# A change to a kernel

A Trainium2 kernel in raw Bass. Each change is traced through the code before it is run; then its result is given, and at the end why.

## The inputs

From the reference program:

~~~python
kernel_name = 'mk_decoder_postln_d1_seqx_r4_542f23'
~~~

The reference program's inputs, by name, type and shape:

~~~text
x: float32 [8, 512, 256]
ctx_1024: float32 [8, 512, 256]
L0_attn_Wqkv: float32 [256, 768]
L0_attn_Wout: float32 [256, 256]
L0_xattn_w_q: float32 [256, 256]
L0_xattn_b_q: float32 [256]
L0_xattn_w_k: float32 [256, 256]
L0_xattn_b_k: float32 [256]
L0_xattn_w_v: float32 [256, 256]
L0_xattn_b_v: float32 [256]
L0_xattn_w_o: float32 [256, 256]
L0_xattn_b_o: float32 [256]
L0_ffn_gate_w: float32 [8, 256]
L0_ffn_we_gate: float32 [8, 256, 256]
L0_ffn_we_up: float32 [8, 256, 256]
L0_ffn_we_down: float32 [8, 256, 256]
L0_ffn_ws_gate: float32 [512, 256]
L0_ffn_ws_up: float32 [512, 256]
L0_ffn_ws_down: float32 [256, 512]
~~~

## The kernel

This version passes the check below. Parts that the changes do not touch are left out, as marked.

~~~python
import concourse.bass as bass
from concourse import mybir
from contextlib import ExitStack
from dataclasses import dataclass, field
import numpy as np
F32 = mybir.dt.float32
F32R = mybir.dt.float32r
ALU = mybir.AluOpType
ACT = mybir.ActivationFunctionType
AX = mybir.AxisListType
P = 128
B, T, D = 8, 512, 256
H, HD = 16, 16
TT = T // P
FC = D // P
HG = 4
NG = H // HG
HM = H // FC
NSC, RING = 3, 4
# ... lines 20 to 25 left out
NMAX = H * TT
# ... lines 27 to 33 left out
FIRST, SECOND = 0, 1
SELF, CROSS = 0, 1
LAG = 2
TASKS = {
# ... lines 38 to 80 left out
AHEAD = 3
GATE = B + 3
# ... lines 83 to 90 left out
SPLIT = ("q", "k", "ck", "cq", "xt", "nt0", "nt1", "nm0", "nm1", "x", "c")
def exists(b):
    return not isinstance(b, int) or 0 <= b < B
def shifted(table, k):
    return {s: [(kind, n, k + off) for kind, n, off in table[s] if exists(k + off)] for s in table}
@dataclass
class Half:
# ... lines 98 to 122 left out
    def ring_users(self):
        users = []
        for s in range(STEPS):
            turn = self.maxima(s)
# ... lines 127 to 133 left out
    def owners(self):
# ... lines 135 to 148 left out
    return kind in PER and kind not in ("x", "c")
def job_at(kind):
    return NM_AT if kind in ("nm0", "nm1") else JOB_AT
# ... lines 152 to 158 left out
        before = (CROSS, b - 3) if exists(b - 3) else (SELF, b - 1)
    else:
        before = (SELF, b + LAG) if exists(b + LAG) else (CROSS, b - 1)
# ... lines 162 to 168 left out
def first(k, before=None):
# ... lines 170 to 173 left out
def second(k, before=None):
# ... lines 175 to 193 left out
def behind_loop():
# ... lines 195 to 204 left out
    post = Half("post", shifted(TASKS[FIRST], B + 2), last, None, None, c7, c6, c7, result={14: B - 1})
    return [seventh, fifth, sixth, last, post]
def upto(kind, b, n):
    return b * PER[kind] + n + 1
def upto_x1b(b):
    return b * (TT + 1) + TT
def wait_alone(eng, s, value, met, least):
    value = value if isinstance(value, int) else eng.snap(eng.to_reg(value))
    eng.wait_ge(met, least)
    eng.wait_ge(s, value)
# ... lines 215 to 222 stand in the diff
            return ctx.enter_context(nc.sbuf_tensor(name, shape, dt))
        def sem(name):
            return ctx.enter_context(nc.semaphore(name))
        stage = sb("stage", [P, FC, SLOTS, T], F32R)
        nf = sb("nf", [P, 2, FC, T], F32R)
        ot = sb("ot", [P, NG, T])
# ... lines 229 to 258 left out
        one = sb("one", [P, 1])
# ... lines 260 to 270 left out
        lo_done = {k: sem(f"{k}_lo") if k in ("q", "k", "x", "c") else read[k] for k in SPLIT}
# ... lines 272 to 276 left out
        smax_done, max_done, st_done, exp_done, pv_done, oev_done = (
# ... lines 278 to 311 left out
        def _(sp):
# ... lines 313 to 327 left out
            def stack(inst, before, g):
# ... lines 329 to 331 left out
                if before:
                    free = before[1] * NMAX + 4 * TT * (g + 1)
                    free = free if isinstance(free, int) else sp.snap(sp.to_reg(free))
# ... lines 335 to 432 left out
        def _(pool):
# ... lines 434 to 447 left out
            def split_lo(kind, b, n, out, value, high):
                pool.wait_ge(hi_done[kind], upto(kind, b, n))
                nc.gpsimd.tensor_tensor(out, value, high.bitcast(F32), ALU.subtract).then_inc(lo_done[kind], 1)
# ... lines 451 to 506 left out
        def _(act):
# ... lines 508 to 524 left out
            def split_hi(kind, b, n, out, value, bias=None):
                if kind in job_done and kind not in ("q", "k"):
                    act.wait_ge(job_done[kind], upto(kind, b, n))
                if bias is None:
                    ins = nc.scalar.activation(out, value, ACT.Copy)
                else:
                    ins = nc.scalar.activation(out, value, ACT.Identity, bias=bias)
                ins.then_inc(hi_done[kind], 1)
# ... lines 533 to 550 left out
            def task(kind, n, b, slot):
# ... lines 552 to 559 left out
                if kind in ("v", "cv"):
                    a = SELF if kind == "v" else CROSS
                    room = values_room((a, b))
                    held = b - 2 if isinstance(b, int) and room != 2 and values_room((a, b - 1)) == 2 else b - 1
# ... lines 564 to 620 left out
            def half(h):
                if h.name == "own0":
                    act.wait_ge(w_ready, 3)
                for s in range(STEPS):
                    if h.name == "second" and isinstance(h.k, int) and h.k == -1:
# ... lines 626 to 631 left out
                            share_of_stack(0)
                        if s == 7:
# ... lines 634 to 639 stand in the diff
                    for j in range(HG):
                        if j == NM_AT + 1:
                            for kind, n, b in h.table.get(s, []):
                                if kind in ("nm0", "nm1"):
                                    rows_hi(kind, n, b, h.slots[kind, n], h.cur, h.prv)
                        if h.cur:
# ... lines 646 to 652 left out
                            nc.scalar.activation(prob[:, s % 2, j, :], ps_sc[:, score_bank(h.cur, HG * s + j), :],
                                                 ACT.Exp, scale=HD ** -0.5).then_inc(exp_done[a], 1)
                    if s == 0 and h.tail:
                        head_outputs(h.tail, h.older, NG - 1)
# ... lines 657 to 664 stand in the diff
            def weights_lo(of, at):
                dve.wait_ge(w_hi, at)
                nc.vector.tensor_tensor(w[:, LO, :, of], staged_self[:, :, of], w[:, HI, :, of].bitcast(F32),
                                        ALU.subtract).then_inc(w_ready, 1)
            weights_lo(QK, 2)
            def split_lo(kind, b, n, out, high, value, bias=None):
                dve.wait_ge(hi_done[kind], upto(kind, b, n))
                if bias is None:
                    ins = nc.vector.tensor_tensor(out, value, high.bitcast(F32), ALU.subtract)
                else:
                    ins = nc.vector.scalar_tensor_tensor(out=out, in0=value, scalar=bias, in1=high.bitcast(F32),
                                                         op0=ALU.add, op1=ALU.subtract)
                ins.then_inc(read[kind], 1)
# ... lines 678 to 689 left out
            def task(kind, n, b, slot):
# ... lines 691 to 749 left out
                if kind in ("w0", "w1"):
# ... lines 751 to 763 left out
                    nc.vector.tensor_tensor(res[:, at, :], bank(slot).rearrange("p (t n) -> p t n", t=2),
                                            (x1c if a else xin)[:, at, :], ALU.add).then_inc(read[kind], 1)
# ... lines 766 to 771 left out
            def half(h):
                slots = h.slots
                for s in range(STEPS):
                    turn = h.maxima(s)
# ... lines 776 to 783 left out
                    for j in range(HG):
                        if j == NM_AT + 1:
                            for kind, n, b in h.table.get(s, []):
                                if kind in ("nm0", "nm1"):
                                    task(kind, n, b, slots[kind, n])
                        if turn:
# ... lines 790 to 795 stand in the diff
            pe.wait_ge(consts, 6)
            pe.wait_ge(w_hi, 1)
            def products(out, pairs):
                parts = [(a, b) for a, b in ((HI, HI), (HI, LO), (LO, HI))]
                for n, (l, r) in enumerate(pairs):
                    for k, (a, b) in enumerate(parts):
                        ins = nc.tensor.matmul(out, l(a), r(b), start=(n == 0 and k == 0),
                                               stop=(n == len(pairs) - 1 and k == len(parts) - 1))
                return ins
            def free(user):
                if user and user[0] == "max":
                    (a, b), n = user[1:]
                    pe.wait_ge(max_done[a], b * NMAX + n + 1)
                elif user:
                    kind, n, b = user
                    pe.wait_ge(read[kind], upto(kind, b, n))
# ... lines 812 to 823 left out
            def turn(n, slot, src):
                for t in range(TT):
                    ins = nc.tensor.transpose(bank(slot)[:, P * t:P * t + P], src[:, t, P * n:P * n + P], ident[:, :])
                return ins
# ... lines 828 to 870 left out
            def scores(inst, before, s, j):
                (a, b), g, c = inst, s // TT, s % TT
                h, n = HG * g + j, HG * s + j
                if n >= NSC:
                    pe.wait_ge(exp_done[a], b * NMAX + n - NSC + 1)
                elif before:
                    m = max(m for m in range(NMAX) if score_bank(before, m) == score_bank(inst, n))
                    pe.wait_ge(exp_done[before[0]], before[1] * NMAX + m + 1)
                if c == 0 and j == 0:
                    pe.wait_ge(mrow_in[a][g % 2], b * 128 + (g // 2) * 64 + 64)
                rows = slice(SIDE * (h % 2), SIDE * (h % 2) + NPROD + 2)
                nc.tensor.matmul(ps_sc[:, score_bank(inst, n), :], qk[rows, 1, h // 2, P * c:P * c + P], qk[rows, 0, h // 2, :],
                                 start=True, stop=True).then_inc(st_done[a], 1)
            def head_outputs(inst, before, s):
                (a, b), g, c = inst, s // TT, s % TT
                pe.wait_ge(exp_done[a], b * NMAX + HG * s + HG)
# ... lines 887 to 889 left out
                if c == 0:
                    if g:
                        pe.wait_ge(oev_done[a], b * NG + g)
                    elif before:
                        pe.wait_ge(oev_done[before[0]], before[1] * NG + NG)
                for j in range(HG):
                    ins = nc.tensor.matmul(ps_out[32 * j:32 * j + 32, :], va[:, values_room(inst), c, HG * g + j, :],
                                           prob[:, s % 2, j, :], start=(c == 0), stop=(c == TT - 1),
                                           tile_position=(0, 32 * j))
# ... lines 899 to 918 stand in the diff
                    pe.wait_ge(consts, 10)
                if h.name == "own2":
                    pe.wait_ge(consts, 11)
                owners, slots = (h.before.owners() if h.before else [None] * RING), h.slots
# ... lines 923 to 927 left out
                for s in range(STEPS):
                    turn = h.maxima(s)
                    for j in range(HG):
# ... lines 931 to 935 left out
                        if h.cur:
                            scores(h.cur, h.prv, s, j)
                        if turn:
                            inst, n = turn[j]
                            scores_max(inst, n, take(("max", inst, n), ("max", inst[0], n)))
                        for kind, n, b in h.table.get(s, []):
# ... lines 942 to 954 stand in the diff
EXPERTS = list(range(NE, NE + NSHARED)) + list(range(NE))
NX = len(EXPERTS)
I = 256
IC = I // P
CAP = -(-5 * B * T * 2 // (4 * NE))
PLACES = NE * CAP
CH = 256
CT = CH // P
NCH = CAP // CH
# ... lines 964 to 968 left out
ROUTE_STEPS = 29
SELECTED = 16
CHOSEN = 19
TOKENS = B * T
ROW_W, ROW_N = D, D + NE
ROW = D + 2 * NE
PICKS = 3
KEPT = NCH
HELD = 4
EARLY = 2
# ... lines 979 to 999 stand in the diff
        def sem(name):
            return ctx.enter_context(nc.semaphore(name))
        w1 = sb("we1", [P, 2, 3, FC, I], F32R)
        before = sb("before", [P, P], BF16)
# ... lines 1004 to 1009 left out
        sg = sb("sg", [P, 2, T])
        h = sb("h", [P, 2, T])
        hf = sb("hf", [P, 2, 2, IC, T], F32R)
        ym = sb("ym", [P, MARGIN, TT, D])
        st6 = sb("st62", [P, 2, TT, 6])
# ... lines 1015 to 1027 stand in the diff
        extra = sb("extra", [P, CT, 1])
        dest = sb("dest", [P, KEPT, CT], U32)
        ys = sb("ys", [P, NCH, CT, D])
# ... lines 1031 to 1034 left out
        ps_gu, ps_dn, ps_t = banks
        logits = ps_t[:, 1, 0:TT * NE].rearrange("p (t e) -> p t e", t=TT)
        counts = ps_t[:, 1, P:P + (TT + 1) * NE].rearrange("p (t e) -> p t e", e=NE)
        w_in = [sem("w_in0"), sem("w_in1")]
# ... lines 1039 to 1046 stand in the diff
        sums_out = [sem(f"sums_out{q}") for q in range(MARGIN)]
        scattered = [sem(f"scattered{q}") for q in range(HELD)]
        xs_in = [sem(f"xs_in{c}") for c in range(NCH)]
        picked = sem("picked")
        added = [sem(f"added{c}") for c in range(NCH)]
        even_in = [sem(f"even_in{s}") for s in range(3)]
        last_done, total_done, moments_done, rstd_done, norm_done = (
            sem("last_done"), sem("total_done"), sem("moments_done"), sem("rstd2d"), sem("norm_done"))
        out_done = sem("out_done")
        TURNS, NJ = (B - AHEAD) * FC, len(JOBS)
        PER_BLOCK = 16 * 2 * TT
        block = ctx.enter_context(nc.Block())
        def after(eng, s, value):
            if not (isinstance(value, int) and value <= 0):
                eng.wait_ge(s, value)
        def by_pairs(eng, count, body, unit=1):
# ... lines 1063 to 1101 left out
        def _(sp):
            def load_block(i):
                sp.dma_start(xin[:, i % HELD, :, 0:D], odd_rows[i]).then_inc(x_in[i % HELD], 16)
            def load_weights(n, expert):
                sp.dma_start(wraw[:, n % 2, :, :, :], w_moe[expert]).then_inc(w_in[n % 2], 16)
# ... lines 1107 to 1111 left out
            load_weights(2, EXPERTS[2])
            for i in range(B):
                if i + HELD < B:
                    sp.wait_ge(scattered[i % HELD], PER_BLOCK * (i // HELD + 1))
                    if i + HELD == B - 1:
                        sp.wait_ge(x2_out, B * 16)
# ... lines 1118 to 1132 stand in the diff
                    if is_chunk(g - 1):
                        wait_alone(sp, picked, PICKS * g, x_in[0], 16)
                        wait_alone(sp, xt_done, TURNS + g, x_in[0], 16)
                    load_chunk(g + NCH - 1, (j - 1) % NCH)
                e = 2 * kk + j // NCH
                if j % NCH == 3 and (not isinstance(e, int) or 1 <= e < NE - 3):
                    wait_alone(sp, w_lo, e + 2 + NSHARED, x_in[0], 16)
# ... lines 1140 to 1143 left out
            for c in range(NCH):
                sp.wait_ge(added[c], 16 * CT * (NE - 1))
            sp.wait_ge(dn_done, of_chunk(CHUNKS - NCH - 1))
            for n in range(6):
                load_even(n)
            for c in range(NCH):
                sp.wait_ge(added[c], 16 * CT * NE)
# ... lines 1151 to 1161 left out
        def _(pool):
# ... lines 1163 to 1183 left out
            def add(kk, j):
# ... lines 1185 to 1219 left out
            for pair in range(2):
# ... lines 1221 to 1224 left out
                nc.gpsimd.tensor_tensor(rstd[:, q, at, :], mv[:, q, at, 1:2], eps[:, at, :], ALU.add).then_inc(last_done, 1)
                nc.gpsimd.tensor_tensor(shift[:, q, at, :], mv[:, q, at, 0:1], mone[:, at, :], ALU.mult).then_inc(last_done, 1)
# ... lines 1227 to 1229 left out
                nc.gpsimd.tensor_tensor(shift[:, q, at, :], shift[:, q, at, :], rstd[:, q, at, :], ALU.mult).then_inc(last_done, 1)
        @block.scalar
        def _(act):
            def split_hi(at, par, loaded):
                act.wait_ge(w_in[par], 16 * (loaded - 1 + par))
                nc.scalar.activation(weights[at][:, HI, :, :, :].rearrange("p a f i -> p (a f i)"),
                                     wraw[:, par, :, :, :].rearrange("p a f i -> p (a f i)"),
                                     ACT.Copy).then_inc(w_hi, 1)
            def x_hi(i, f):
                act.wait_ge(xt_done, (i - AHEAD) * FC + f + 1)
                nc.scalar.activation(xf[:, i, HI, f, :], ps_t[:, 0, :], ACT.Copy).then_inc(xhi_done, 1)
            def table(function, i):
# ... lines 1242 to 1248 stand in the diff
                    act.wait_ge(h_done, of_chunk(CHUNKS - 2 + c))
                elif j:
                    act.wait_ge(h_done, of_job(j - 1, c))
                nc.scalar.activation(sg[:, c, :], ps_gu[:, 2 * c, :], ACT.Silu).then_inc(silu_done, 1)
            def h_hi(j, c):
                act.wait_ge(h_done, of_job(j, c))
                if c == 0:
                    if j in (LATE, LATE + 1):
                        act.wait_ge(dn_done, of_chunk(CHUNKS - 2 + j - LATE))
                    elif j >= 2:
                        act.wait_ge(dn_done, of_job(j - 2, 1))
                nc.scalar.activation(hf[:, j % 2, HI, c, :], h[:, c, :], ACT.Copy).then_inc(hhi_done, 1)
            def keep(j):
                for pair in range(2):
                    act.wait_ge(dn_done, of_job(j, pair))
                    if j >= B + MARGIN:
                        act.wait_ge(total_done, 2 * (j - MARGIN - B) + pair + 1)
                    if pair == 0 and MARGIN <= j < B + MARGIN:
                        act.wait_ge(sums_out[j % MARGIN], 16 * (j // MARGIN))
                    nc.scalar.activation(ym[:, j % MARGIN, 2 * pair:2 * pair + 2, :].rearrange("p t d -> p (t d)"),
                                         ps_dn[:, pair, :], ACT.Copy).then_inc(ym_done, 1)
            def keep_logits(i):
                act.wait_ge(products_done, i + 1)
                if i:
# ... lines 1273 to 1283 stand in the diff
                if i:
                    h_hi(i, 0)
                gate(i, 1)
                if i + 1 < B:
                    keep_logits(i + 1)
# ... lines 1289 to 1307 stand in the diff
                    act.wait_ge(gu_done, gu_of_chunk(g - 2, 1))
                else:
                    act.wait_ge(gu_done, gu_of_job(LATE - 2 + g, 3))
                nc.scalar.activation(xf[:, B - 2 + p, HI, :, 0:CH], ps_t[:, p, :].rearrange("p (f t) -> p f t", f=FC),
                                     ACT.Copy).then_inc(xhi_done, 1)
# ... lines 1313 to 1319 left out
            def chunk(kk, j):
# ... lines 1321 to 1325 left out
                act.wait_ge(gu_done, gu_of_chunk(g, 0))
                act.wait_ge(h_done, of_chunk(g - 2))
                nc.scalar.activation(sg[:, p, :], ps_gu[:, 2 * p, :], ACT.Silu).then_inc(silu_done, 1)
# ... lines 1329 to 1331 left out
                else:
                    act.wait_ge(dn_done, of_job(LATE - 2 + g, 1))
                nc.scalar.activation(hf[:, p, HI, :, 0:CH], h[:, p, :].rearrange("p (c t) -> p c t", c=IC),
                                     ACT.Copy).then_inc(hhi_done, 1)
# ... lines 1336 to 1341 left out
            keep(LATE - 1)
            by_pairs(act, CHUNKS, chunk, NCH)
            def norm(n):
                act.wait_ge(rstd_done, 4 * n + 4)
                for t in range(TT):
# ... lines 1347 to 1353 stand in the diff
                    if j == LATE and c == 0:
                        weigh(CHUNKS - 1, 1, NCH - 1, NE - 1)
                    if c == 1 and LATE < j:
# ... lines 1357 to 1362 stand in the diff
                    act.wait_ge(last_done, 2 * t + 4)
                nc.scalar.activation(total(B - 1)[:, t, :], total(B - 1)[:, t, :], ACT.Identity, scale=rstd[:, (B - 1) % 2, t, :],
                                     bias=shift[:, (B - 1) % 2, t, :]).then_inc(norm_done, 1)
        @block.vector
        def _(dve):
            nc.vector.memset(sel[:, TT, :], 0.0).then_inc(w_lo, 1)
            nc.vector.memset(carry[:, :, :], 0.0).then_inc(ready, 2)
            def split_lo(at, par, n):
                dve.wait_ge(w_hi, n)
                nc.vector.tensor_tensor(weights[at][:, LO, :, :, :].rearrange("p a f i -> p (a f i)"),
                                        wraw[:, par, :, :, :].rearrange("p a f i -> p (a f i)"),
                                        weights[at][:, HI, :, :, :].rearrange("p a f i -> p (a f i)").bitcast(F32),
                                        ALU.subtract).then_inc(w_lo, 1)
            def x_lo(i, f):
                dve.wait_ge(xhi_done, (i - AHEAD) * FC + f + 1)
                nc.vector.tensor_tensor(xf[:, i, LO, f, :], ps_t[:, 0, :], xf[:, i, HI, f, :].bitcast(F32),
                                        ALU.subtract).then_inc(xlo_done, 1)
            dve.wait_ge(ready, 2)
            v = nc.vector
            mx, total_e, inv, top1, j1, top2, j2, den = (r4[:, k, :, :] for k in range(8))
# ... lines 1383 to 1434 stand in the diff
                step(v.tensor_tensor(prod[:, :, :, :].rearrange("p c t e -> p c (t e)"),
                                     choice[:, :, :, :].rearrange("p c t e -> p c (t e)"),
                                     pos.rearrange("p t e -> p (t e)").unsqueeze(1).to_broadcast([P, 2, TT * NE]),
                                     ALU.mult))
                step(v.tensor_reduce(place2[:, :, :].rearrange("p c t -> p (c t)"),
                                     prod[:, :, :, :].rearrange("p c t e -> p (c t) e"), axis=AX.X, op=ALU.add))
# ... lines 1441 to 1447 left out
            def product(j, c):
                dve.wait_ge(silu_done, of_job(j, c))
                dve.wait_ge(gu_done, gu_of_job(j, 2 * c + 1))
                if j == LATE:
                    dve.wait_ge(hlo_done, of_chunk(CHUNKS - 2 + c))
                elif j:
                    dve.wait_ge(hlo_done, of_job(j - 1, c))
                nc.vector.tensor_tensor(h[:, c, :], ps_gu[:, 2 * c + 1, :], sg[:, c, :], ALU.mult).then_inc(h_done, 1)
            def h_lo(j, c):
# ... lines 1457 to 1466 stand in the diff
                    product(0, 1)
                if AHEAD <= i + 1 < B:
                    x_lo(i + 1, 1)
                h_lo(i, 0)
                if i == 0:
                    h_lo(0, 1)
                take_counts(i)
                place(i)
# ... lines 1475 to 1488 stand in the diff
                if is_chunk(g - 1):
                    dve.wait_ge(picked, PICKS * g)
                number_of = xs[:, c, :, ROW_N:ROW_N + 1]
                nc.vector.scalar_tensor_tensor(out=extra[:, :, :], in0=number_of, scalar=0.0, in1=spare[:, c, :, :],
                                               op0=ALU.is_equal, op1=ALU.mult).then_inc(picked, 1)
                nc.vector.tensor_copy(cw[:, c, :, :], xs[:, c, :, bass.ds(ROW_W + e, 1)]).then_inc(picked, 1)
                dve.wait_ge(picked, PICKS * g + 1)
                nc.vector.scalar_tensor_tensor(out=dest[:, c, :].unsqueeze(2), in0=number_of, scalar=float(TOKENS),
                                               in1=extra[:, :, :], op0=ALU.add, op1=ALU.add).then_inc(picked, 1)
            def chunk_lo(g, p):
                dve.wait_ge(xhi_done, TURNS + g + 1)
                x_part = xf[:, B - 2 + p, :, :, 0:CH]
                nc.vector.tensor_tensor(x_part[:, LO, :, :], ps_t[:, p, :].rearrange("p (f t) -> p f t", f=FC),
                                        x_part[:, HI, :, :].bitcast(F32), ALU.subtract).then_inc(xlo_done, 1)
            def chunk(kk, j):
# ... lines 1504 to 1508 left out
                dve.wait_ge(gu_done, gu_of_chunk(g, 1))
                dve.wait_ge(hlo_done, of_chunk(g - 2))
                nc.vector.tensor_tensor(h[:, p, :], ps_gu[:, 2 * p + 1, :], sg[:, p, :], ALU.mult).then_inc(h_done, 1)
# ... lines 1512 to 1533 left out
            def moments(n):
                q = n % 2
                if n < EARLY:
                    sum_in(dve, n)
                else:
                    add_kept(n)
                for t in range(TT):
                    if n >= EARLY and t % 2 == 0:
                        dve.wait_ge(total_done, 2 * n + t // 2 + 1)
                    stats(n, t)
                if n >= 2:
                    dve.wait_ge(norm_done, TT * (n - 1))
                for t in range(TT):
                    dve.wait_ge(moments_done, 2 * TT * n + TT + t)
                    nc.vector.bn_aggr(mv[:, q, t, :], st6[:, q, t, :]).then_inc(moments_done, 1)
            def last_moments():
# ... lines 1550 to 1552 left out
                for pair in range(2):
# ... lines 1554 to 1556 left out
                    nc.vector.tensor_tensor(mine, ps_dn[:, pair, :], mine, ALU.add).then_inc(total_done, 1)
                    dve.wait_ge(total_done, 2 * n + pair + 1)
                    for t in (2 * pair, 2 * pair + 1):
                        stats(n, t)
# ... lines 1561 to 1567 stand in the diff
                    if j == LATE:
# ... lines 1569 to 1574 stand in the diff
            def products(o, pairs):
                parts = ((HI, HI), (HI, LO), (LO, HI))
                for n, (l, r) in enumerate(pairs):
                    for k, (a, b) in enumerate(parts):
                        ins = nc.tensor.matmul(o, l(a), r(b), start=(n == 0 and k == 0),
                                               stop=(n == len(pairs) - 1 and k == len(parts) - 1))
                return ins
            def turn(i, f):
                if f == 0:
                    pe.wait_ge(x_in[i % HELD], 16 * (i // HELD + 1))
                after(pe, xlo_done, (i - AHEAD) * FC + f)
                for t in range(TT):
                    ins = nc.tensor.transpose(ps_t[:, 0, P * t:P * t + P], xin[:, i % HELD, t, P * f:P * f + P],
                                              ident[:, :])
                ins.then_inc(xt_done, 1)
            def count(i):
                pe.wait_ge(step_done, i * ROUTE_STEPS + SELECTED)
# ... lines 1592 to 1595 left out
                ins.then_inc(cnt_done, 1)
# ... lines 1597 to 1609 left out
            def down_pair(j, pair):
                i, n = JOBS[j]
                if pair == 0:
                    pe.wait_ge(hlo_done, of_job(j, IC - 1))
                if j == LATE:
                    pe.wait_ge(ym_done, out_of_chunk(CHUNKS - 2 + pair, CT - 1))
# ... lines 1616 to 1626 left out
            def score(i):
                after(pe, xlo_done, (i - AHEAD) * FC + FC)
                products(ps_t[0:NE, 0, :], [(lambda a, f=f: wg[:, a, f, :], lambda b, f=f: xf[:, i, b, f, :])
                                            for f in range(FC)]).then_inc(products_done, 1)
            def turn_logits(i):
                pe.wait_ge(kept_done, i + 1)
                after(pe, ready, i + 2)
# ... lines 1634 to 1639 stand in the diff
            count(0)
            gate_or_up(1, 0, 1)
            gate_or_up(1, 1, 0)
            turn_logits(1)
# ... lines 1644 to 1654 stand in the diff
                gate_or_up(i, 1, 0)
                count(i)
                gate_or_up(i, 1, 1)
# ... lines 1658 to 1663 stand in the diff
            def chunk_turn(g, p, c, e):
                pe.wait_ge(xs_in[c], 16 * (e + 1))
# ... lines 1666 to 1675 left out
            def chunk_down(g, p, at):
                pe.wait_ge(hlo_done, of_chunk(g))
                if is_chunk(g - 2):
                    pe.wait_ge(ym_done, out_of_chunk(g - 2, CT - 1))
                else:
                    pe.wait_ge(ym_done, out_of_job(LATE - 1, g))
# ... lines 1682 to 1686 left out
            def chunk(kk, j):
# ... lines 1688 to 1693 left out
                for kind in range(2):
# ... lines 1695 to 1699 left out
                    ins.then_inc(gu_done, 1)
                if is_chunk(g - 1):
                    chunk_down(g - 1, 1 - p, 2 + (j - 1) % (2 * NCH) // NCH)
            pe.wait_ge(w_lo, 2)
# ... lines 1704 to 1717 left out
            down(NJ - 1)
SCRATCH = {"x2": [TOKENS + CAP, D], "hbm_self": [FC, P, SLOTS, T], "hbm_cross": [FC, P, SLOTS, T],
           "slots_x": [CHUNKS, P, CT, ROW], "sums": [TOKENS + CAP, D]}
BANKS = {"ps_gu": 4, "ps_dn": 2, "ps_t": 2}
def banks_ahead(nc):
# ... lines 1723 to 1734 stand in the diff
                    scratch["x2"], scratch["hbm_self"], scratch["hbm_cross"], scratch["slots_x"],
                    scratch["sums"], ap["w_moe"][EXPERTS[0]], ap["w_gate"], ap["index"], ap["numbers"], x2_out, rooms, banks, held, made)
    moe_phase(nc, scratch["x2"], scratch["slots_x"], scratch["sums"], ap["w_moe"], out, x2_out, rooms, banks, held, made)
def layout(inp):
    f = {k: np.asarray(v) for k, v in inp.items()}
# ... lines 1740 to 1752 left out
    gate = np.concatenate([f["L0_ffn_we_gate"], shared(f["L0_ffn_ws_gate"])]).transpose(0, 2, 1)
# ... lines 1754 to 1781 left out
~~~

## The check

Each version is built for the chip and then run in the instruction-level simulator with its race detector on. The run must end, and the outputs must be finite and agree with the reference within bounds. A version can fail by a data race, a semaphore race, a deadlock, NaN or inf, wrong values, a read of memory that it has not written, or a refusal by the build. The simulator fills memory that was never written with NaN and refuses most reads of bytes that still belong to an earlier tile.

## Change 1, to the kernel above

~~~diff
--- before.py
+++ after.py
@@ -215,8 +215,8 @@
 def attention_phase(nc, x, xT, cT, w_att, tables, b_cols, bo_rows, x2, hbm_self, hbm_cross, slots_x, sums,
                     w_first, w_gate, index, numbers, x2_out, rooms, banks, held, made):
     expert_rooms, block_rooms, raw_rooms = rooms
-    ident, wg, wgraw, idx, tok, spare, by_expert = held
-    gu_done, products_done, kept_done, logits_done = made
+    ident, wg, wgraw, idx, tok, spare, by_expert, r4, r32, choice, sel = held
+    gu_done, products_done, kept_done, logits_done, shift_done, rexp_done, step_done = made
     ps_gu, _, ps_t = banks
     with ExitStack() as ctx:
         def sb(name, shape, dt=F32):
@@ -634,6 +634,12 @@
                             share_of_stack(1)
                     if h.name == "own0" and s == 6:
                         weights_hi(REST, staged_rest)
+                    if h.name == "post" and s == 5:
+                        act.wait_ge(products_done, 1)
+                        nc.scalar.activation(by_expert[:, :], ps_gu[0:NE, 3, :], ACT.Copy).then_inc(kept_done, 1)
+                    if h.name == "post" and s == 13:
+                        act.wait_ge(shift_done, 1)
+                        nc.scalar.activation(r32[:, 1, :, :], r32[:, 0, :, :], ACT.Exp).then_inc(rexp_done, 1)
                     for kind, n, b, slots in h.behind(s):
                         if kind not in ("nm0", "nm1"):
                             task(kind, n, b, slots.get((kind, n)))
@@ -657,8 +663,6 @@
                     if h.cur and s % TT == 0 and s:
                         head_outputs(h.cur, h.prv, s // TT - 1)
             every_period(act, half)
-            act.wait_ge(products_done, 1)
-            nc.scalar.activation(by_expert[:, :], ps_t[0:NE, 0, :], ACT.Copy).then_inc(kept_done, 1)
         @block.vector
         def _(dve):
             nc.vector.memset(qk[32:SIDE, 1, :, :].bitcast(F32), 1.0).then_inc(w_ready, 1)
@@ -790,6 +794,8 @@
                             inst, n = turn[j]
                             maximum(inst, h.prv if inst is h.cur else h.cur or h.prv, n, slots["max", inst[0], n])
             every_period(dve, half)
+            choose_experts(dve, nc.vector, 0, ps_gu[:, 3, 0:TT * NE].rearrange("p (t e) -> p t e", t=TT), r4, r32, choice,
+                           idx[:, 0, :, :], sel, logits_done, shift_done, rexp_done, step_done)
         @block.tensor
         def _(pe):
             pe.wait_ge(w_ready, 2)
@@ -899,20 +905,21 @@
                 ins.then_inc(pv_done[a], 1)
             def first_block(c, kind):
                 if (c, kind) == (0, 0):
-                    pe.wait_ge(lo_done["c"], upto("c", GATE, 0))
-                    pe.wait_ge(lo_done["xt"], upto("xt", B, 1))
                     pe.wait_ge(exp_done[CROSS], B * NMAX)
-                    pe.wait_ge(oev_done[CROSS], B * NG)
+                if (c, kind) == (1, 1):
+                    pe.wait_ge(shift_done, 1)
                 products(ps_gu[:, 2 * c + kind, :], [(lambda a, f=f: expert_rooms[:, 0, a, kind, f, P * c:P * c + P],
                                 lambda p, f=f: block_rooms[:, 0, p, f, :]) for f in range(FC)]).then_inc(gu_done, 1)
-            def first_logits(owners):
-                free(owners[2])
-                products(ps_t[0:NE, 0, :], [(lambda a, f=f: wg[:, a, f, :], lambda p, f=f: block_rooms[:, 0, p, f, :])
-                                            for f in range(FC)]).then_inc(products_done, 1)
-                free(owners[3])
+            def first_score():
+                pe.wait_ge(lo_done["c"], upto("c", GATE, 0))
+                pe.wait_ge(lo_done["xt"], upto("xt", B, 1))
+                pe.wait_ge(oev_done[CROSS], B * NG)
+                products(ps_gu[0:NE, 3, :], [(lambda a, f=f: wg[:, a, f, :], lambda p, f=f: block_rooms[:, 0, p, f, :])
+                                             for f in range(FC)]).then_inc(products_done, 1)
+            def first_logits():
                 pe.wait_ge(kept_done, 1)
                 for t in range(TT):
-                    ins = nc.tensor.transpose(ps_t[:, 1, NE * t:NE * t + NE], by_expert[:, P * t:P * t + P], ident[0:NE, 0:NE])
+                    ins = nc.tensor.transpose(ps_gu[:, 3, NE * t:NE * t + NE], by_expert[:, P * t:P * t + P], ident[0:NE, 0:NE])
                 ins.then_inc(logits_done, 1)
             def half(h):
                 if h.name == "own0":
@@ -942,13 +949,14 @@
                             if is_job(kind) and j == job_at(kind):
                                 job(kind, n, b, take((kind, n, b), (kind, n)))
                     if h.name == "post" and s == 4:
+                        first_score()
+                    if h.name == "post" and s == 8:
                         first_block(0, 0)
-                    if h.name == "post" and s == 8:
+                        first_logits()
+                    if h.name == "post" and s == 10:
                         first_block(0, 1)
-                    if h.name == "post" and s == 10:
                         first_block(1, 0)
                         first_block(1, 1)
-                        first_logits(owners)
             every_period(pe, half)
 NE = 8
 NSHARED = 2
@@ -979,21 +987,55 @@
 JOBS = [(i, 0) for i in range(B)] + [(i, 1) for i in range(B - EARLY, B)] + [(i, 1) for i in range(B - EARLY)]
 LATE = B + EARLY
 MARGIN = 4
-MOMENTS_AT = {(12, 0): 0, (12, 1): 1, (13, 0): 2, (13, 1): 3, (14, 0): 4, (15, 0): 5, (15, 1): 6}
-NORM_AT = {(12, 1): 0, (13, 0): 1, (13, 1): 2, (14, 0): 3, (14, 1): 4, (15, 1): 5}
+MOMENTS_AT = {(12, 0): 0, (12, 1): 1, (13, 0): 2, (13, 1): 3, (14, 0): 4, (14, 1): 5}
+NORM_AT = {(12, 1): 0, (13, 0): 1, (13, 1): 2, (14, 0): 3}
 SPARE_P = 32
 SPARE_A = CAP // (B * SPARE_P)
 ROOMS = {"we": [3, 2, 3, FC, I], "x2f": [B, 2, FC, T], "weraw": [2, 3, FC, I]}
 def rooms_ahead(nc):
     with ExitStack() as ctx:
         return [ctx.enter_context(nc.sbuf_tensor(name, [P] + ROOMS[name], F32 if name == "weraw" else F32R)) for name in ROOMS]
+def wide(a):
+    return a.to_broadcast([P, TT, NE])
+def make_step(eng, step_done, i, done):
+    def step(ins):
+        done[0] += 1
+        ins.then_inc(step_done, 1)
+        eng.wait_ge(step_done, i * ROUTE_STEPS + done[0])
+    return step
+def choose_experts(eng, v, i, logits, r4, r32, choice, number, sel, logits_done, shift_done, rexp_done, step_done):
+    mx, total_e, inv, top1, j1, top2, j2 = (r4[:, k, :, :] for k in range(7))
+    shifted, e, s, eq, cand, rest = (r32[:, k, :, :] for k in range(6))
+    one, two = (choice[:, c, :, :] for c in range(2))
+    done = [0]
+    step = make_step(eng, step_done, i, done)
+    eng.wait_ge(logits_done, i + 1)
+    step(v.tensor_reduce(mx, logits, axis=AX.X, op=ALU.max))
+    v.tensor_tensor(shifted, logits, wide(mx), ALU.subtract).then_inc(shift_done, 1)
+    eng.wait_ge(rexp_done, i + 1)
+    step(v.tensor_reduce(total_e, e, axis=AX.X, op=ALU.add))
+    step(v.reciprocal(inv, total_e))
+    step(v.tensor_tensor(s, e, wide(inv), ALU.mult))
+    step(v.tensor_reduce(top1, s, axis=AX.X, op=ALU.max))
+    step(v.tensor_tensor(eq, s, wide(top1), ALU.is_equal))
+    step(v.tensor_tensor(cand, eq, number, ALU.mult))
+    step(v.tensor_reduce(j1, cand, axis=AX.X, op=ALU.min))
+    step(v.tensor_tensor(one, number, wide(j1), ALU.is_equal))
+    step(v.scalar_tensor_tensor(out=rest, in0=one, scalar=-2.0, in1=s, op0=ALU.mult, op1=ALU.add))
+    step(v.tensor_reduce(top2, rest, axis=AX.X, op=ALU.max))
+    step(v.tensor_tensor(eq, rest, wide(top2), ALU.is_equal))
+    step(v.tensor_tensor(cand, eq, number, ALU.mult))
+    step(v.tensor_reduce(j2, cand, axis=AX.X, op=ALU.min))
+    step(v.tensor_tensor(two, number, wide(j2), ALU.is_equal))
+    step(v.tensor_tensor(sel[:, 0:TT, :], one, two, ALU.add))
+    assert done[0] == SELECTED, done
 def moe_phase(nc, x2, slots_x, sums, w_moe, out, x2_out, rooms, banks, held, made):
     with ExitStack() as ctx:
         def sb(name, shape, dt=F32):
             return ctx.enter_context(nc.sbuf_tensor(name, shape, dt))
         expert_rooms, xf, wraw = rooms
-        ident, wg, wgraw, idx, tok, spare, by_expert = held
-        gu_done, products_done, kept_done, logits_done = made
+        ident, wg, wgraw, idx, tok, spare, by_expert, r4, r32, choice, sel = held
+        gu_done, products_done, kept_done, logits_done, shift_done, rexp_done, step_done = made
         sums_room = sb("totals", [P, 9, TT, D])
         for name in ("x2f", "weraw"):
             sb("held_" + name, [P] + ROOMS[name])
@@ -1015,13 +1057,9 @@
         mv = sb("mv2", [P, 2, TT, 2])
         rstd = sb("rstd2", [P, 2, TT, 1])
         shift = sb("shift", [P, 2, TT, 1])
-        r4 = sb("r4", [P, 8, TT, 1])
-        r32 = sb("r32", [P, 9, TT, NE])
-        choice = sb("choice", [P, 2, TT, NE])
         prod = sb("prod", [P, 2, TT, NE])
         place2 = sb("place2", [P, 2, TT])
         scat = sb("scat", [P, HELD, 2, TT], U32)
-        sel = sb("sel", [P, TT + 1, NE], BF16)
         carry = sb("carry", [P, 1, NE])
         xs = sb("xs", [P, NCH, CT, ROW])
         cw = sb("cw", [P, KEPT, CT, 1])
@@ -1039,8 +1077,7 @@
         w_hi, w_lo, consts, ready = sem("we_hi"), sem("we_lo"), sem("consts2"), sem("ready")
         x_in = [sem(f"x2_in{q}") for q in range(HELD)]
         xt_done, xhi_done, xlo_done = sem("xt2_done"), sem("xhi_done"), sem("xlo_done")
-        shift_done, exp_done, step_done, cnt_done = (
-            sem("shift_done"), sem("rexp_done"), sem("step_done"), sem("cnt_done"))
+        cnt_done = sem("cnt_done")
         silu_done, h_done, hhi_done, hlo_done = (
             sem("silu_done"), sem("h_done"), sem("hhi_done"), sem("hlo_done"))
         dn_done, ym_done = sem("dn_done"), sem("ym_done")
@@ -1118,15 +1155,18 @@
                     load_block(i + HELD)
                 sp.wait_ge(ym_done, out_of_job(i, 1))
                 sp.dma_start(even_rows[i], ym[:, i % MARGIN, :, :]).then_inc(sums_out[i % MARGIN], 16)
-                if i < 3:
-                    sp.wait_ge(w_lo, i + 2)
-                    load_weights(i + 3, EXPERTS[i + 3])
+                if i == 6:
+                    sp.wait_ge(w_lo, 2)
+                    load_weights(3, EXPERTS[3])
             def load_chunk(g, c):
                 sp.dma_start(xs[:, c, :, :], slots_x[g]).then_inc(xs_in[c], 16)
             for i in range(B - HELD, B):
                 sp.wait_ge(scattered[i % HELD], PER_BLOCK * (i // HELD + 1))
             for g in range(NCH - 1):
                 load_chunk(g, g)
+            for n in (4, 5):
+                sp.wait_ge(w_lo, n - 1)
+                load_weights(n, EXPERTS[n])
             def chunk(kk, j):
                 g = chunk_of(kk, j)
                 if is_chunk(g + NCH - 1):
@@ -1242,7 +1282,7 @@
                 nc.scalar.activation(warm[:, int(function == ACT.Exp), i:i + 1], eps[:, 0, :], function)
             def scores(i):
                 act.wait_ge(shift_done, i + 1)
-                nc.scalar.activation(r32[:, 1, :, :], r32[:, 0, :, :], ACT.Exp).then_inc(exp_done, 1)
+                nc.scalar.activation(r32[:, 1, :, :], r32[:, 0, :, :], ACT.Exp).then_inc(rexp_done, 1)
             def gate(j, c):
                 act.wait_ge(gu_done, gu_of_job(j, 2 * c))
                 if j == LATE:
@@ -1273,11 +1313,8 @@
                     act.wait_ge(logits_done, i)
                 nc.scalar.activation(by_expert[:, :], ps_t[0:NE, 0, :], ACT.Copy).then_inc(kept_done, 1)
             act.wait_ge(consts, 7)
-            scores(0)
             table(ACT.Silu, 0)
             for i in range(B):
-                if AHEAD <= i + 1 < B:
-                    x_hi(i + 1, 0)
                 gate(i, 0)
                 if AHEAD <= i + 1 < B:
                     x_hi(i + 1, 1)
@@ -1289,19 +1326,23 @@
                 if i == 0:
                     h_hi(0, 0)
                 h_hi(i, 1)
+                if AHEAD <= i + 2 < B:
+                    x_hi(i + 2, 0)
                 if i + 1 < B:
                     table(ACT.Exp, i + 1)
                     scores(i + 1)
                     table(ACT.Silu, i + 1)
                 if i:
                     keep(i - 1)
-                if 1 <= i + 1 < 4:
-                    split_hi(i + 1, (i + 1) % 2, (i + 1) // 2 + 1)
+                if i == 5:
+                    split_hi(1, 1, 1)
             for j in range(B, LATE):
                 for c in range(IC):
                     gate(j, c)
                     h_hi(j, c)
                 keep(j - 1)
+                n = j - B + 2
+                split_hi(n, n % 2, n // 2 + 1)
             def chunk_hi(g, p):
                 act.wait_ge(xt_done, TURNS + g + 1)
                 if is_chunk(g - 2):
@@ -1347,7 +1388,7 @@
                     nc.scalar.activation(total(n)[:, t, :], total(n)[:, t, :], ACT.Identity, scale=rstd[:, n % 2, t, :],
                                          bias=shift[:, n % 2, t, :]).then_inc(norm_done, 1)
             weigh(CHUNKS - 2, 0, NCH - 2, NE - 1)
-            for j in range(LATE, NJ):
+            for j in range(LATE, NJ - 1):
                 for c in range(IC):
                     gate(j, c)
                     h_hi(j, c)
@@ -1357,6 +1398,13 @@
                         keep(j - 1)
                     if (j, c) in NORM_AT:
                         norm(NORM_AT[j, c])
+            for c in range(IC):
+                gate(NJ - 1, c)
+            norm(B - 4)
+            for c in range(IC):
+                h_hi(NJ - 1, c)
+            keep(NJ - 2)
+            norm(B - 3)
             norm(B - 2)
             for t in range(TT):
                 if t % 2 == 0:
@@ -1383,52 +1431,23 @@
             shifted, e, s, eq, cand, rest, pos, past, weight = (r32[:, k, :, :] for k in range(9))
             one, two = (choice[:, c, :, :] for c in range(2))
             number, first_place = (idx[:, c, :, :] for c in range(2))
-            def wide(a):
-                return a.to_broadcast([P, TT, NE])
-            def make_step(i, done):
-                def step(ins):
-                    done[0] += 1
-                    ins.then_inc(step_done, 1)
-                    dve.wait_ge(step_done, i * ROUTE_STEPS + done[0])
-                return step
             def choose(i):
-                done = [0]
-                step = make_step(i, done)
-                dve.wait_ge(logits_done, i + 1)
-                step(v.tensor_reduce(mx, logits, axis=AX.X, op=ALU.max))
-                v.tensor_tensor(shifted, logits, wide(mx), ALU.subtract).then_inc(shift_done, 1)
-                dve.wait_ge(exp_done, i + 1)
-                step(v.tensor_reduce(total_e, e, axis=AX.X, op=ALU.add))
-                step(v.reciprocal(inv, total_e))
-                step(v.tensor_tensor(s, e, wide(inv), ALU.mult))
-                step(v.tensor_reduce(top1, s, axis=AX.X, op=ALU.max))
-                step(v.tensor_tensor(eq, s, wide(top1), ALU.is_equal))
-                step(v.tensor_tensor(cand, eq, number, ALU.mult))
-                step(v.tensor_reduce(j1, cand, axis=AX.X, op=ALU.min))
-                step(v.tensor_tensor(one, number, wide(j1), ALU.is_equal))
-                step(v.scalar_tensor_tensor(out=rest, in0=one, scalar=-2.0, in1=s, op0=ALU.mult, op1=ALU.add))
-                step(v.tensor_reduce(top2, rest, axis=AX.X, op=ALU.max))
-                step(v.tensor_tensor(eq, rest, wide(top2), ALU.is_equal))
-                step(v.tensor_tensor(cand, eq, number, ALU.mult))
-                step(v.tensor_reduce(j2, cand, axis=AX.X, op=ALU.min))
-                step(v.tensor_tensor(two, number, wide(j2), ALU.is_equal))
-                step(v.tensor_tensor(sel[:, 0:TT, :], one, two, ALU.add))
-                assert done[0] == SELECTED, done
+                choose_experts(dve, v, i, logits, r4, r32, choice, number, sel, logits_done, shift_done, rexp_done, step_done)
             def weigh_choice(i):
                 done = [SELECTED]
-                step = make_step(i, done)
+                step = make_step(dve, step_done, i, done)
                 step(v.scalar_tensor_tensor(out=den, in0=top1, scalar=1e-20, in1=top2, op0=ALU.add, op1=ALU.add))
                 step(v.reciprocal(inv, den))
                 step(v.tensor_tensor(weight, s, wide(inv), ALU.mult))
                 assert done[0] == CHOSEN, done
             def take_counts(i):
-                step = make_step(i, [CHOSEN])
+                step = make_step(dve, step_done, i, [CHOSEN])
                 dve.wait_ge(cnt_done, i + 1)
                 step(v.tensor_tensor(pos, counts[:, 0:TT, :], carry[:, :, :].to_broadcast([P, TT, NE]), ALU.add))
                 v.tensor_tensor(carry[:, :, :], carry[:, :, :], counts[:, TT:TT + 1, :], ALU.add).then_inc(ready, 1)
             def place(i):
                 q, done = i % HELD, [CHOSEN + 1]
-                step = make_step(i, done)
+                step = make_step(dve, step_done, i, done)
                 step(v.tensor_scalar(past, pos, float(CAP), float(PLACES), ALU.is_ge, ALU.mult))
                 step(v.tensor_tensor(pos, pos, first_place, ALU.add))
                 step(v.tensor_tensor(pos, pos, past, ALU.add))
@@ -1457,10 +1476,7 @@
                 dve.wait_ge(hhi_done, of_job(j, c))
                 nc.vector.tensor_tensor(hf[:, j % 2, LO, c, :], h[:, c, :], hf[:, j % 2, HI, c, :].bitcast(F32),
                                         ALU.subtract).then_inc(hlo_done, 1)
-            choose(0)
             for i in range(B):
-                if AHEAD <= i + 1 < B:
-                    x_lo(i + 1, 0)
                 weigh_choice(i)
                 product(i, 0)
                 if i == 0:
@@ -1475,14 +1491,18 @@
                 if i:
                     product(i, 1)
                     h_lo(i, 1)
-                if 1 <= i < 4:
-                    split_lo(i, i % 2, i)
+                if i == 6:
+                    split_lo(1, 1, 1)
+                if AHEAD <= i + 2 < B:
+                    x_lo(i + 2, 0)
                 if i + 1 < B:
                     choose(i + 1)
             for j in range(B, LATE):
                 for c in range(IC):
                     product(j, c)
                     h_lo(j, c)
+                n = j - B + 2
+                split_lo(n, n % 2, n)
             def pick(g, c, e):
                 after(dve, added[c], 16 * CT * e)
                 dve.wait_ge(xs_in[c], 16 * (e + 1))
@@ -1561,7 +1581,7 @@
                     for t in range(2):
                         dve.wait_ge(moments_done, 2 * TT * n + 4 * pair + 1 + t)
                         nc.vector.bn_aggr(mv[:, q, 2 * pair + t, :], st6[:, q, 2 * pair + t, :]).then_inc(moments_done, 1)
-            for j in range(LATE, NJ):
+            for j in range(LATE, NJ - 1):
                 for c in range(IC):
                     product(j, c)
                     h_lo(j, c)
@@ -1569,6 +1589,11 @@
                         add_kept(c)
                     if (j, c) in MOMENTS_AT:
                         moments(MOMENTS_AT[j, c])
+            for c in range(IC):
+                product(NJ - 1, c)
+            for c in range(IC):
+                h_lo(NJ - 1, c)
+            moments(B - 2)
             last_moments()
         @block.tensor
         def _(pe):
@@ -1634,6 +1659,9 @@
                 for t in range(TT):
                     ins = nc.tensor.transpose(logits[:, t, :], by_expert[:, P * t:P * t + P], ident[0:NE, 0:NE])
                 ins.then_inc(logits_done, 1)
+            def turn_ahead(i):
+                pe.wait_ge(kept_done, i)
+                turn(i, 0)
             score(1)
             gate_or_up(1, 0, 0)
             pe.wait_ge(consts, 7)
@@ -1644,11 +1672,10 @@
             gate_or_up(1, 1, 1)
             score(2)
             down(0)
+            turn_ahead(AHEAD)
             count(1)
             turn_logits(2)
             for i in range(2, B):
-                if i + 1 < B:
-                    turn(i + 1, 0)
                 gate_up(i, 0)
                 if i + 1 < B:
                     turn(i + 1, 1)
@@ -1658,6 +1685,8 @@
                 if i + 1 < B:
                     score(i + 1)
                 down_pair(i - 1, 0)
+                if i + 2 < B:
+                    turn_ahead(i + 2)
                 if i + 1 < B:
                     turn_logits(i + 1)
                 down_pair(i - 1, 1)
@@ -1723,12 +1752,14 @@
     with ExitStack() as ctx:
         return [ctx.enter_context(nc.psum_tensor(name, [P, n, T], F32)) for name, n in BANKS.items()]
 HELD_ROOMS = {"ident": [P, P], "wg": [P, 2, FC, NE], "wgraw": [P, FC, NE], "idx": [P, 2, TT, NE], "tok": [P, TT, 1],
-              "spare": [P, NCH, CT, 1], "by_expert": [NE, T]}
+              "spare": [P, NCH, CT, 1], "by_expert": [NE, T], "r4": [P, 8, TT, 1], "r32": [P, 9, TT, NE],
+              "choice": [P, 2, TT, NE], "sel": [P, TT + 1, NE]}
+HELD_TYPES = {"wg": F32R, "sel": BF16}
 def program(nc, ap, scratch, out):
     with ExitStack() as ctx:
         x2_out = ctx.enter_context(nc.semaphore("x2_out"))
-        made = [ctx.enter_context(nc.semaphore(n)) for n in ("gu_done", "products_done", "kept_done", "logits_done")]
-        held = [ctx.enter_context(nc.sbuf_tensor(n, shape, F32R if n == "wg" else F32)) for n, shape in HELD_ROOMS.items()]
+        made = [ctx.enter_context(nc.semaphore(n)) for n in ("gu_done", "products_done", "kept_done", "logits_done", "shift_done", "rexp_done", "step_done")]
+        held = [ctx.enter_context(nc.sbuf_tensor(n, shape, HELD_TYPES.get(n, F32))) for n, shape in HELD_ROOMS.items()]
         phases(nc, ap, scratch, out, x2_out, rooms_ahead(nc), banks_ahead(nc), held, made)
 def phases(nc, ap, scratch, out, x2_out, rooms, banks, held, made):
     attention_phase(nc, ap["x"], ap["xT"], ap["cT"], ap["w_att"], ap["tables"], ap["b_cols"], ap["bo_rows"],
~~~

### Trace

1. Hunks in order.
   - Attention unpacks r4, r32, choice, sel and shift_done, rexp_done, step_done.
   - ACT "post" gains a by_expert copy from `ps_gu` bank 3 at s=5 and an Exp at s=13.
   - DVE runs `choose_experts` for block 0 after `every_period`.
   - PE moves the first score and logits from `ps_t` to `ps_gu` bank 3, drops `free(owners[2])` and `free(owners[3])`, and waits `shift_done` before `first_block(1, 1)`.
   - MOMENTS_AT and NORM_AT shrink, and `choose_experts` moves to module level.
   - Four tensors and three semaphores become held.
   - SP, ACT and DVE weight loads and splits move later.
   - ACT and DVE lose `scores(0)` and `choose(0)`; x_hi, x_lo and turn move earlier.
   - The last job is unrolled on ACT and DVE, and PE gains `turn_ahead`.

2. Bank 3 in attention. `first_score` waits `oev_done[CROSS]` at B*NG, then writes bank 3 and increments `products_done`. ACT waits 1, copies and increments `kept_done`. PE waits 1 and transposes 4 times into columns 0..31, giving `logits_done` 1. DVE reads the bank for the maximum, waits on its step, reads it again, and increments `shift_done`. `first_block(1, 1)` has index 2*1+1=3 and waits `shift_done` 1. Each pair of engines on bank 3 has a completion semaphore between them.

3. Could the removed frees expose `ps_t`? `score(1)` writes `ps_t` bank 0 in the next phase. PE has by then waited `shift_done` 1, which DVE issues after every half, so DVE's ring reads are behind it. ACT's ring reads generally precede DVE's low-part reads through `hi_done`. The printed lines give no failure here.

4. Could the new waits form a cycle? PE waits `shift_done` at s=10 while DVE must finish "post" first. The old code used both `ps_t` banks at s=10 with no later guard, so later ring jobs are unlikely. ACT waits `products_done` at s=5 and `shift_done` at s=13. The task tables and `behind` are left out, so no cycle can be shown.

5. Operands and types. `HELD_TYPES` keeps wg F32R and sel BF16, and the rest are F32 as before. Sizes are r4 128 B, r32 1152 B, choice 256 B and sel 80 B, so attention grows by 1616 B per partition. The total cannot be formed. The reduce inputs from PSUM are single-source. `number` is `idx[:, 0]`, whose load is in left-out lines; the old DVE code shows no private wait for it either, so that stays open.

6. Blocks 1 and 2 in the second phase. `turn_ahead(3)` waits `kept_done` 3, so ACT has copied score 2 out of `ps_t` bank 0 before the transpose. ACT `keep_logits(2)` stands in its trip 1 after `gate(1, 1)`, whose products PE issued earlier. ACT `x_hi(3, 0)` waits `xt_done` 1, DVE `x_lo(3, 0)` waits `xhi_done` 1, and PE `turn(3, 1)` waits `xlo_done` 1. For a middle trip, i=4 gives `turn_ahead(6)` with `kept_done` 6 and `xlo_done` 6, and DVE supplied that with `x_lo(5, 1)` in its trip 4. At i=6, i+2 is 8 and the turn is skipped. This ordering holds.

7. Weights. SP preloads into raw slots 1 and 0. ACT `split_hi(1, 1, 1)` waits `w_in[1]` at 16, and DVE `split_lo(1, 1, 1)` follows at i=6 with `w_lo` 2. SP then reloads slot 1. The trips j=8 and j=9 split 2 (`w_in[0]` 16) and 3 (`w_in[1]` 32). SP reloads 4 at `w_lo` 3 and 5 at `w_lo` 4. These counts agree.

8. Tail. NJ=16 and LATE=10. ACT j=14 does `norm(3)` and `keep(13)`, then both gates of 15, then `norm(4)`. DVE `moments(5)` needs `norm_done` 16, met by norms 0..3. `moments(6)` needs 20, met by `norm(4)`, and job 14 is kept after `h_hi(15, c)`. `keep(14)` needs `total_done` 5 and 6 from `add_kept(2)`. No cycle appears, and each n is still visited once.

9. What did removing `choose(0)` from the second phase take with it? The phase opens on DVE with `nc.vector.memset(sel[:, TT, :], 0.0).then_inc(w_lo, 1)`. Before the change this memset preceded `choose(0)` on DVE, and `count(0)` on PE waited `step_done` at 0*29+16. The sixteenth increment came behind the memset and the chain of waits after it. Now the sixteenth increment is made inside attention, before DVE reaches the memset. `pe.wait_ge(step_done, i * ROUTE_STEPS + SELECTED)` is therefore already met on entry for i=0.

10. Is the row that `count` reads closed another way? `counts` has TT+1 entries, and `take_counts` takes `counts[:, TT:TT + 1, :]` as the block total, which is what a zero fifth row of sel serves. The matmul lines of `count` are left out, but sel has no other printed use for row 4. The waits on PE before `count(0)` are as follows.
    - `score(1)` waits nothing, as `xlo_done` is compared with -2.
    - `consts` 7 is not incremented by the printed opening of the DVE program.
    - `gate_or_up(1, 0, 0)` reuses `ps_gu` bank 0, whose reader is ACT's Silu. A `silu_done` wait would reach only ACT, and ACT's `gate(0, 0)` waits `gu_done`, made in attention.
    - The explicit `pe.wait_ge(w_lo, 2)` stands much later.

    A wait on `h_done` inside the left-out body of `gate_or_up` would close it, since DVE `product(0, 0)` follows the memset. Nothing printed shows one for the gate half.

11. Would a barrier between the phases help? The memset is inside the second block, as is `count(0)`, so a barrier ahead of both orders neither against the other. The Trainium skill's architecture page states that engines run their own streams and meet only through semaphores. PE's read of sel row 4 and DVE's memset of it then stand unordered. The new use of sel across phases moved only rows 0..3 forward.

12. Weighing. Bank 3, the turns, the weights and the tail close on the printed lines. The possible cycles at ACT s=5 and s=13, the `idx` load and the space growth depend on unseen lines. The strongest printed fault is the lost order between the `sel[:, TT, :]` memset and `count(0)`, present on every schedule unless a hidden `h_done` or `w_lo` wait stands before it. The forecast is a data race on sel.

Verdict before the run: it fails with a data race (chance of passing: 36 in 100).

### Result

The version failed with a data race.

~~~text
RaceCondition: Single-core race (core 0)
READ(sel) without proper synchronization with prior op WRITE(sel) which is DVE instruction #1560, but this READ is only synchronized with DVE instructions through #1559.
Prior Instruction I-14111 : DVE Memset out=[dt.uint32@sel_set+16:[[20, 128], [1, 4]]] mode=Const constant=0  update:S[we_lo]++1
Current Instruction I-15657 :  PE Matmult wait:S[step_done]>=16 out=[dt.float32@ps_t_set+640:[[1024, 128], [1, 40]]] in=[dt.bfloat16@sel_set:[[40, 128], [1, 40]], dt.bfloat16@before_set:[[128, 128], [1, 128]]] start_tensor_calc=True stop_tensor_calc=False tile_size=(128, 128) tile_position=(0, 0) 
~~~

## Trying a fix

Step 9 found this: the `we_lo` memset, DVE #1560, is what PE's `count(0)` matmul reads, but `step_done>=16` now reaches only #1559. The repair must order that memset before the read. A PE wait for `w_lo` 1 does so without shifting any count.

~~~diff
--- before.py
+++ after.py
@@ -1666,4 +1666,5 @@
             gate_or_up(1, 0, 0)
             pe.wait_ge(consts, 7)
+            pe.wait_ge(w_lo, 1)
             count(0)
             gate_or_up(1, 0, 1)
~~~

The memset makes the first increment of `w_lo` and waits for nothing from this phase's PE, so the new wait is met and adds no cycle. The second increment comes in DVE's trip 6, behind `cnt_done` and the memset, so it cannot race with the wait. No space or total changes. What remains open is a fault hidden later in the run, in the moved weight splits, the early turns or the unrolled last job, whose printed counts agree. Chance of passing: 77 in 100.

The patched version passed the check.

The run confirms the cause and passes the simulator's check; the patched version was not run on a chip. The wait cures the fault: it orders the memset of row 4 before `count(0)` and adds no more order than that read needs. It gives up no part of the change, only the freedom of `count(0)` to start before the memset ends. The printed lines show no second place: `carry` is guarded by `dve.wait_ge(ready, 2)`.

## Why change 1 failed

The deciding rule, that engines meet only through semaphores, is in the Trainium skill's architecture page, which calls unsynchronised access to the same memory a real hazard. Before the change, `nc.vector.memset(sel[:, TT, :], 0.0)` stood ahead of `choose(0)` on DVE, so the wait of `count(0)` for the choice covered row 4 too, by its place in DVE's stream. A chip could sum stale row 4 into the counts; not run.

The trace in hindsight. The forecast was right, and steps 9 to 11 decided it; they hold. Recounted: SELECTED is 16, 0*29+16 is 16, the held tensors add 128+1152+256+80 = 1616 B, and `xlo_done` for `score(1)` compares with -2.

Step 10 rested on left-out bodies of `count` and `gate_or_up`. The message settles both doubts: the matmul reads all 40 elements, and no hidden wait covers the memset. Steps 3 and 4 rested on left-out ring and task lines, and step 5 left the `idx` load and the space total open. The patched version keeps all of that code and passes, so those doubts close for the check.

To carry over. When a producer's semaphore increments are moved earlier in its engine's stream, list every other access that the old wait covered by its place in that stream, such as an initialising memset of another row of the same tensor, and check that each is still ordered before the access on the other engine that conflicts with it.
